# A change to a kernel

A Trainium2 kernel in raw Bass. Each change is traced through the code before it is run; then its result is given, and at the end why.

## The inputs

The reference program's inputs, by name, type and shape:

~~~text
L0_attn_x: float32 [2, 2048, 128]
L0_attn_sin: float32 [512, 8]
L0_attn_cos: float32 [512, 8]
L0_attn_decay: float32 [16, 2, 1]
L0_attn_Wq: float32 [128, 128]
L0_attn_Wv: float32 [128, 128]
L0_attn_Wo: float32 [128, 128]
L0_attn_Wg: float32 [128, 128]
L0_attn_ln_g: float32 [128]
L0_attn_ln_b: float32 [128]
L0_ffn_Wqkv: float32 [6, 128, 3072]
L0_ffn_q_scale: float32 [6, 64]
L0_ffn_k_scale: float32 [6, 64]
L0_ffn_Wo: float32 [6, 1024, 128]
L0_ffn_ln_g: float32 [6, 128]
L0_ffn_ln_b: float32 [6, 128]
L0_ffn_W1: float32 [6, 128, 682]
L0_ffn_b1: float32 [6, 682]
L0_ffn_W2: float32 [6, 341, 128]
L0_ffn_b2: float32 [6, 128]
L1_attn_Wq: float32 [128, 128]
L1_attn_Wk: float32 [128, 128]
L1_attn_Wv: float32 [128, 128]
L1_attn_Wo: float32 [128, 128]
L1_ffn_norm_weight: float32 [128]
L1_ffn_router_w: float32 [8, 128]
L1_ffn_sw1: float32 [128, 512]
L1_ffn_sb1: float32 [512]
L1_ffn_sw2: float32 [512, 128]
L1_ffn_sb2: float32 [128]
L1_ffn_ew1: float32 [8, 128, 512]
L1_ffn_eb1: float32 [8, 512]
L1_ffn_ew2: float32 [8, 512, 128]
L1_ffn_eb2: float32 [8, 128]
~~~

## The kernel

This version passes the check below. Parts that the changes do not touch are left out, as marked.

~~~python
import concourse.bass as bass
from concourse import mybir
from contextlib import ExitStack
def build_program(nc, t, out, scr, xkeep):
    fp32 = mybir.dt.float32
    bf16 = mybir.dt.bfloat16
    ALU = mybir.AluOpType
    ACT = mybir.ActivationFunctionType
    AX = mybir.AxisListType
    P = 128
    D = 128
    BATCH, SEQ = 2, 2048
    CH = 512
    NC = BATCH * SEQ // CH
    CB = SEQ // CH
    NBLK = CH // P
    WIN = 32
# ... lines 18 to 20 left out
    PAIRS = 8
    NB = NC * NBLK
    G = DEPTH * NB
    BB = SEQ // P
    PADC = WIN + 1
# ... lines 26 to 30 left out
    with ctx:
        def sb(name, shape, dt=fp32):
            return ctx.enter_context(nc.sbuf_tensor(name, shape, dt))
        def sem(name):
            return ctx.enter_context(nc.semaphore(name))
        X = sb("X", [P, NC * CH])
        XL = sb("XL", [P, BATCH, PADC + SEQ])
        XN = sb("XN", [P, BATCH, PADC + SEQ])
        TOK = sb("TOK", [P, NC * NBLK, P])
        XC = sb("XC", [P, NC * CH])
# ... lines 41 to 54 stand in the diff
        mhalf = sb("mhalf", [P, 2 * HEADS + 1])
        wA = sb("wA", [P, 4, D])
        vecA = sb("vecA", [P, 3])
# ... lines 58 to 64 left out
        kTb = sb("kTb", [P, 2, PAIRS * (WIN + P)])
        PTb = sb("PTb", [P, PAIRS * P])
        OTb = sb("OTb", [P, 2, PAIRS * P])
        V2 = sb("V2", [P, 4, CH])
        V3 = sb("V3", [P, 4, CH])
        W1S = [sb(f"w1{x}", [P, 2 * FF]) for x in range(2)]
        W2S = [sb(f"w2{x}", [P, 3, D]) for x in range(2)]
        FVS = [sb(f"fvec{x}", [P, 9]) for x in range(2)]
# ... lines 73 to 75 left out
        PB = [d[:, x * CH:(x + 1) * CH] for d in (D01, D23, D45, D67) for x in range(2)]
        ST2 = [d[:, :].rearrange("p (h n) -> p h n", h=2) for d in (D01, D67)]
        XS = TOK[:, :, :].rearrange("p a b -> p (a b)")
        S1, S2, EX, PN = [OTb[:, x // 2, (x % 2) * CH:(x % 2 + 1) * CH] for x in range(4)]
# ... lines 80 to 92 left out
        XSB, XHB = hh[:, 4, 384:512], hh[:, 5, 384:512]
        TS = [wA[:, 2 * x:2 * x + 2, :].rearrange("p a n -> p (a n)").rearrange("p (a d) -> p a d", d=DH) for x in range(2)]
        def chunk(buf, c):
            return buf[:, c * CH:(c + 1) * CH]
# ... lines 97 to 117 left out
        XR = RB
        QST = [r[:, :].bitcast(bf16) for r in (RA, X)]
        KST = [TOK[:, :, :].rearrange("p a b -> p (a b)").bitcast(bf16), XC[:, :].bitcast(bf16)]
        VALL = XL[:, :, :].rearrange("p a n -> p (a n)")[:, 0:NC * CH].rearrange("p (n f) -> p n f", f=D)
        OTOK = XN[:, :, :].rearrange("p a n -> p (a n)")[:, 0:NC * CH].rearrange("p (n f) -> p n f", f=D)
        SPL = hh[:, :, :].rearrange("p a n -> p (a n)").bitcast(bf16).rearrange("p (a q s n) -> p a q s n", a=2, q=2, s=3)
        REST = V2[:, :, :].rearrange("p (a q) n -> p a q n", q=2)
        CHUNKS = NG * CB
        PTE = [hh[:, 0:4, :], V2[:, :, :], V3[:, :, :]]
        PAIR = [D01, D23, D67]
        VG = [r[:, 0:GH * NT * 9].rearrange("p (h b f) -> p h b f", h=GH, f=9) for r in (qTb, PTb)]
        oTs = kTb[:, 0, 0:CH]
        NE = 8
        HF = 4
        mvec = sb("mvec", [P, 37])
        bias2 = sb("bias2", [9, D])
        routw = sb("routw", [P, NE])
        tri_e = sb("tri_e", [P, NE, NE])
        PR = sb("PR", [P, NC * NBLK, NE])
        CM = sb("CM", [P, NC * NBLK, NE + 1])
        RK = [sb(f"RK{i}", [P, NC * NBLK, NE]) for i in range(2)]
        XAB, SQB = [RK[0][:, :, :].rearrange("p a e -> p (a e)")[:, x * P:(x + 1) * P] for x in range(2)]
        CEN = [r[:, :, :].rearrange("p a e -> p (a e)")[:, x * P:(x + 1) * P] for r, x in ((RK[1], 0), (RK[1], 1), (PR, 0))]
# ... lines 141 to 148 stand in the diff
        SW2 = S2.rearrange("p (k n) -> p k n", k=HF)
        HB = [XC[:, 0:2048].rearrange("p (k n) -> p k n", k=HF), XC[:, 2048:4096].rearrange("p (k n) -> p k n", k=HF),
# ... lines 151 to 159 stand in the diff
            "normed", "scaled", "projA_ready", "scanned", "gated", "silu_ready", "gatedmul", "outA_ready", "x1_ready",
            "pads_zero", "attw_in0", "attw_in1", "qsb_in0", "qsb_in1", "tabs_ready", "ffw_in0", "ffw_in1", "zero_ready", "vw_zero", "vwin0", "vwin1",
            "xs0_ready", "xs_ready", "att_projq", "att_projk", "turnq", "turnk", "scored", "v_ready", "turnp", "pvdone", "y_ready",
# ... lines 163 to 165 left out
            "shift_f", "late3", "up01", "bank3_read", "var_f", "eps_f", "norm_f", "affine", "gelu", "hmul", "down",
            "layer_out",
            "w1att_in", "x2_ready", "c_proj", "c_hi", "c_rest", "c_mid", "c_low", "c_vcopy", "split_out0", "split_out1",
            "ones_ready", "sum_ones", "stacks_in0", "stacks_in1", "tri_ready", "vgroup",
# ... lines 170 to 178 stand in the diff
        assert len(FIRST) == ITEMS
        TOTAL = NG * ITEMS
        LAG = 22
# ... lines 182 to 188 left out
        UNIT_NO = {u: m for m, u in enumerate(UNITS)}
# ... lines 190 to 197 left out
        def diagonals(i):
            g, n = divmod(i, ITEMS)
            return g * NT + sum(kt >= 4 * c for c, kt in ITEM[:n + 1])
# ... lines 201 to 206 stand in the diff
                pe.wait_ge(s[src_sem], src_at(c))
                if c >= 2:
                    pe.wait_ge(s["centered"], k * NC + c - 1)
                pe.matmul(PB[c % 2][:, :], mean_w, src(c), start=True, stop=True).then_inc(s["mean_ready"], 1)
            for c in range(NC):
# ... lines 212 to 218 left out
                if c >= 1:
                    spread(pe, k, c - 1)
            spread(pe, k, NC - 1)
        def spread(pe, k, c):
# ... lines 223 to 230 left out
        def norm_vector(dve, k, src, dst, after=None, rms=False):
# ... lines 232 to 234 left out
            for c in range(NC):
# ... lines 236 to 241 left out
                else:
                    dve.tensor_scalar(var_s[:, c % 2, :], PB[2 + c % 2][:, 0:NBLK], EPS, None, ALU.add).then_inc(s["var_copied"], 1)
# ... lines 244 to 246 left out
        def norm_apply(dve, k, c, dst, after, rms):
# ... lines 248 to 251 left out
            else:
                dve.tensor_tensor(dst(c), dst(c), PB[c % 2][:, :], ALU.mult).then_inc(s["normed"], 1)
# ... lines 254 to 284 left out
        def _(sp):
            sp.dma_start(con[:, :], t["con"]).then_inc(s["const_in"], 16)
# ... lines 287 to 289 left out
            def layer_weights(l, piece):
                x = l % 2
                cols = slice(piece * 1024, piece * 1024 + 1024)
                if piece == 0:
# ... lines 294 to 299 left out
                    else:
                        sp.wait_ge(s["layer_out"], (l - 1) * NB)
                        sp.wait_ge(s["tabs_ready"], (l - 1) * NB)
                    sp.dma_start(QSB[x], t["qsb"][l].rearrange("p (a d) -> p a d", a=4)).then_inc(s[f"qsb_in{x}"], 16)
                sp.dma_start(WB[x][:, cols], t["watt"][l][:, cols]).then_inc(s[f"attw_in{x}"], 16)
                if piece == 3:
                    sp.dma_start(W1S[x][:, :], t["W1"][l]).then_inc(s[f"ffw_in{x}"], 16)
                    sp.dma_start(W2S[x][:, :, :], t["W2"][l]).then_inc(s[f"ffw_in{x}"], 16)
                    sp.dma_start(FVS[x][:, :], t["fvec"][l]).then_inc(s[f"ffw_in{x}"], 16)
# ... lines 309 to 327 left out
            sp.dma_start(xkeep, X[:, :]).then_inc(s["x_stored"], 16)
            for n in range(G):
                if n % NB in (10, 12, 14, 16):
# ... lines 331 to 333 left out
                    else:
                        sp.wait_ge(s["y_added"], (DEPTH - 1) * NB)
                        cols = slice(piece * 1024, piece * 1024 + 1024)
                        sp.dma_start(XR[:, cols], xkeep[:, cols]).then_inc(s["x_back"], 16)
                straddling_windows(n)
            sp.dma_start(mvec[:, :], t["mvec"]).then_inc(s["mvec_in"], 16)
# ... lines 340 to 377 left out
            sp.dma_start(EW1, t["ew1"].rearrange("e p n -> p e n")).then_inc(s["moew_in"], 16)
            sp.dma_start(EW2, t["ew2"]).then_inc(s["moew_in"], 16)
            sp.dma_start(SW1, t["sw1"]).then_inc(s["moew_in"], 16)
# ... lines 381 to 391 stand in the diff
            pool.memset(XN[:, :, 0:PADC], 0.0).then_inc(s["pads_zero"], 1)
            pool.memset(zero_w[:, :], 0.0).then_inc(s["zero_ready"], 1)
# ... lines 394 to 400 left out
            def att_pool(st):
# ... lines 402 to 414 left out
                if 0 <= st - 1 < G:
                    sh = SH[(st - 1) % 2].rearrange("p (a n) -> p a n", n=64)
                    pool.wait_ge(s["recip"], st)
                    pool.tensor_tensor(sh, sh, rr[:, :].unsqueeze(2).to_broadcast([P, HEADS, 64]), ALU.mult).then_inc(s["pnorm"], 1)
                if 0 <= st + 3 < G:
                    g = st + 3
                    pool.wait_ge(s["rotq"], g + 1)
                    pool.tensor_tensor(M1Q[st % 3], M1Q[st % 3], M2[:, 0:1024], ALU.add).then_inc(s["addq"], 1)
                    pool.wait_ge(s["rotk"], g + 1)
                    pool.tensor_tensor(M1K[st % 3], M1K[st % 3], M2[:, 1024:2048], ALU.add).then_inc(s["addk"], 1)
                if st + 4 < G:
                    scaled_tables(st + 4)
            def scaled_tables(g):
# ... lines 428 to 433 left out
                pool.tensor_tensor(TS[g % 2], TAB[:, :, n % BB, :], QSB[l % 2], ALU.mult).then_inc(s["tabs_ready"], 1)
# ... lines 435 to 469 left out
            def split_max(cg):
# ... lines 471 to 473 left out
                pool.tensor_scalar(nneg[:, :], mxa[:, :], -1.0, None, ALU.mult).then_inc(s["neg"], 1)
# ... lines 475 to 496 left out
            pool.memset(tri_e[:, :, :], 0.0).then_inc(s["rank_tri"], 1)
            pool.memset(CM[:, :, NE:NE + 1], 1.0).then_inc(s["rank_tri"], 1)
            pool.wait_ge(s["rank_tri"], 2)
            for e in range(1, NE):
                m = pool.memset(tri_e[:, e, 0:e], 1.0)
            m.then_inc(s["rank_tri"], 1)
        @block.scalar
        def _(act):
            norm_scalar(act, 0, lambda c: chunk(XC, c))
            for c in range(NC):
                act.wait_ge(s["projA_ready"], c + 1)
                act.activation(chunk(RB, c), PB[4 + c % 2][:, :], ACT.Silu).then_inc(s["silu_ready"], 1)
# ... lines 509 to 511 left out
            def first_input(c):
# ... lines 513 to 516 left out
                act.activation(XN[64:128, b, a0:a0 + CH], XL[64:128, b, a0 - 1:a0 - 1 + CH], ACT.Copy).then_inc(s["xs0_ready"], 1)
# ... lines 518 to 520 left out
            def gelu(b, f):
                fn = FT[f][1]
                return act.activation(GLB[0:fn, f, :], D23[0:fn, UP_AT[1][f]:UP_AT[1][f] + P], ACT.Gelu,
                                      bias=FVS[(b // NB) % 2][0:fn, 5 + f:6 + f])
            def att_scalar(st):
                ffn = ffn_of(st)
                if 0 <= st - 2 < G:
# ... lines 528 to 530 left out
                    act.activation(OTb[:, st % 2, :].rearrange("p (a r n) -> p a r n", a=PAIRS, r=2),
                                   D01[:, :].rearrange("p (r a n) -> p a r n", r=2, a=PAIRS), ACT.Copy)\
                       .then_inc(s["o_copied_tok"], 1)
                if 0 <= st < G:
# ... lines 535 to 538 left out
                    act.activation(qTb[:, :], D45[:, :], ACT.Copy).then_inc(s["qt_copied"], 1)
# ... lines 540 to 542 left out
                    act.activation(KT[st % 2][:, :, WIN:WIN + P], D67[:, :].rearrange("p (a n) -> p a n", a=PAIRS), ACT.Copy)\
                       .then_inc(s["kt_copied"], 1)
                    if st % BB:
                        act.wait_ge(s["kt_copied"], g)
                        act.activation(KT[st % 2][:, :, 0:WIN], KT[1 - st % 2][:, :, P:P + WIN], ACT.Copy, scale=carry_f)\
                           .then_inc(s["carried"], 1)
                    else:
# ... lines 550 to 555 stand in the diff
                    act.activation(sh, sh, ACT.Exp, scale=float(DH) ** 0.5).then_inc(s["exped"], 1)
                if st + 3 < G:
# ... lines 558 to 570 left out
                if "down" in ffn and ffn["down"] + NB < G:
# ... lines 572 to 574 left out
                    shifted(blk_cols(XN, b % NB), b).then_inc(s["xs_ready"], 1)
                if 0 <= st < G:
# ... lines 577 to 581 left out
                    for x in range(2):
                        act.wait_ge(s["v_ready"], 2 * g + x + 1)
                        act.activation(VW[st % 2][:, x, :], PB[6 + x % 2], ACT.Copy).then_inc(s["v_copied"], 1)
                if 0 <= st - 1 < G:
# ... lines 586 to 588 left out
                    for x in range(2):
                        act.wait_ge(s["turnp"], 2 * g + x + 1)
                        act.activation(PTb[:, x * CH:(x + 1) * CH], PB[6 + x], ACT.Copy).then_inc(s["pt_copied"], 1)
                if ffn and st <= G + 4:
                    act.wait_ge(s["late3"], st - 1)
                if "up" in ffn:
                    b = ffn["up"]
# ... lines 596 to 598 left out
                if "shift" in ffn:
# ... lines 600 to 602 left out
                    if b >= 3:
                        act.wait_ge(s["norm_f"], b - 2)
                    act.activation(SQB, D23[:, CEN_AT:CEN_AT + P], ACT.Square)
                    m = act.activation(CEN[b % 3], D23[:, CEN_AT:CEN_AT + P], ACT.Copy)
                if ffn and st <= G + 4:
                    m.then_inc(s["bank3_read"], 1)
                if "up" in ffn:
                    b = ffn["up"]
# ... lines 611 to 625 stand in the diff
                att_scalar(st)
            def load_keys(g):
                hg, p = divmod(g, 2)
# ... lines 629 to 635 left out
            norm_scalar(act, K_ATT, lambda c: chunk(XC, c))
            for c in range(NC):
# ... lines 638 to 640 left out
                for qk in range(2):
                    act.activation(SPL[:, c % 2, qk, 0, :], PB[(c % 2) * 3 + qk][:, :], ACT.Copy).then_inc(s["c_hi"], 1)
                act.activation(VALL[:, c * NBLK:(c + 1) * NBLK, :].rearrange("p b f -> p (b f)"),
                               PB[(c % 2) * 3 + 2][:, :], ACT.Copy).then_inc(s["c_vcopy"], 1)
                for qk in range(2):
                    act.wait_ge(s["c_rest"], 2 * c + qk + 1)
                    act.activation(SPL[:, c % 2, qk, 1, :], REST[:, c % 2, qk, :], ACT.Copy).then_inc(s["c_mid"], 1)
# ... lines 648 to 652 left out
            def exps(i):
# ... lines 654 to 658 left out
                for hp in range(2):
                    act.wait_ge(s["score2"], 2 * i + hp + 1)
                    act.activation(PTE[i % 3][:, 2 * hp:2 * hp + 2, 0:CH - r * P],
                                   pair_of(("S", i + LAG, hp))[:, :].rearrange("p (h n) -> p h n", h=2)[:, :, 0:CH - r * P],
                                   ACT.Exp, scale=float(HD) ** -0.5).then_inc(s["exp2"], 1)
            def copy_o(cg):
# ... lines 665 to 668 left out
                act.activation(oTs, PB[4], ACT.Copy).then_inc(s["o_copied"], 1)
# ... lines 670 to 681 left out
            for c in range(NC):
                act.wait_ge(s["oF_turned"], c + 1)
                act.activation(chunk(XS, c), PB[c % 2][:, :], ACT.Copy).then_inc(s["oF_copied"], 1)
            norm_scalar(act, K_MOE, lambda c: chunk(XC, c))
            act.wait_ge(s["moew_in"], 16 * 6)
# ... lines 687 to 720 stand in the diff
            m.then_inc(s["const_ready"], 1)
            for c in range(NC):
                dve.wait_ge(s["x_blocks"], c + 1)
                dve.tensor_copy(chunk(X, c), PB[c % 2][:, :]).then_inc(s["x_turned"], 1)
            norm_vector(dve, 0, lambda c: chunk(X, c), lambda c: chunk(XC, c))
            dve.wait_ge(s["wA_in"], 32)
            dve.wait_ge(s["x_blocks"], NC)
            for c in range(NC):
# ... lines 729 to 731 left out
                dve.tensor_tensor_scan(chunk(RA, c), vecA[:, 0:1].to_broadcast([P, CH]), PB[2 + c % 2][:, :],
                                       chunk(RA, c - 1)[:, CH - 1:CH] if c % CB else 0.0, ALU.mult, ALU.add)\
                   .then_inc(s["scanned"], 1)
                dve.wait_ge(s["scanned"], c + 1)
                dve.tensor_tensor(chunk(XS, c), chunk(RA, c), PB[c % 2][:, :], ALU.mult).then_inc(s["gated"], 1)
            def gate(c):
                dve.wait_ge(s["normed"], NC + c + 1)
                dve.tensor_scalar(chunk(XC, c), chunk(XC, c), vecA[:, 1:2], vecA[:, 2:3], ALU.mult, ALU.add)\
# ... lines 740 to 742 left out
                dve.tensor_tensor(chunk(XC, c), chunk(XC, c), chunk(RB, c), ALU.mult).then_inc(s["gatedmul"], 1)
            norm_vector(dve, 1, lambda c: chunk(XS, c), lambda c: chunk(XC, c), after=gate)
            for c in range(NC):
                dve.wait_ge(s["outA_ready"], c + 1)
                dve.tensor_tensor(chunk(X, c), chunk(X, c), PB[c % 2][:, :], ALU.add).then_inc(s["x1_ready"], 1)
            dve.wait_ge(s["x1_ready"], NC)
            norm_vector(dve, 2, lambda c: chunk(X, c), lambda c: inner(XL, c))
            def att_vector(st):
                ffn = ffn_of(st)
                if 0 <= st + 2 < G:
# ... lines 753 to 757 left out
                    dve.tensor_reduce(sums, SQH.rearrange("p (a d) -> p a d", d=DH), AX.X, ALU.add).then_inc(s["reduced"], 1)
# ... lines 759 to 773 left out
                if 0 <= st - 2 < G:
# ... lines 775 to 779 left out
                    else:
                        dve.wait_ge(s["xs_ready"], min(g + 2, G) - NB)
                    dve.tensor_tensor(blk_cols(XL, n), blk_cols(XL, n), D23[:, 0:P], ALU.add).then_inc(s["y_added"], 1)
# ... lines 783 to 789 left out
                if "down" in ffn:
# ... lines 791 to 795 left out
                    dve.scalar_tensor_tensor(blk_cols(XL, b % NB), D23[:, DOWN_AT:DOWN_AT + P], FVS[(b // NB) % 2][:, 8:9],
                                             blk_cols(XL, b % NB), ALU.add, ALU.add).then_inc(s["layer_out"], 1)
                    if b // NB == DEPTH - 1 and b % NB >= NB - NC:
# ... lines 799 to 802 left out
                        dve.tensor_tensor(chunk(XR, c), chunk(XR, c), inner(XL, c), ALU.add).then_inc(s["x2_ready"], 1)
# ... lines 804 to 834 left out
            def late_vector(st):
# ... lines 836 to 838 left out
                if "up" in ffn:
                    if ffn["up"] >= 1:
                        dve.wait_ge(s["down"], ffn["up"])
                    hidden(ffn["up"], 2)
                if "spread" in ffn:
                    b = ffn["spread"]
                    if b >= 1:
                        dve.wait_ge(s["affine"], b)
                    dve.tensor_tensor(XHB, CEN[b % 3], D23[:, SPREAD_AT:SPREAD_AT + P], ALU.mult).then_inc(s["norm_f"], 1)
                if "up" in ffn:
                    dve.wait_ge(s["gelu"], ffn["up"] + 1)
# ... lines 850 to 904 left out
            def store_o(cg):
# ... lines 906 to 912 left out
                dve.tensor_tensor(
                    OTOK[:, b * NT + 4 * c:b * NT + 4 * c + 4, hg * 32:hg * 32 + 32].rearrange("p b (h d) -> p b h d", h=GH),
                    tv[:, :, :, 0:8], o_inv[:, :].rearrange("p (b h) -> p b h", b=NBLK).unsqueeze(3).to_broadcast([P, NBLK, GH, 8]),
                    ALU.mult).then_inc(s["o_stored"], 1)
# ... lines 917 to 926 left out
            for c in range(NC):
                dve.wait_ge(s["out2"], c + 1)
                dve.tensor_tensor(chunk(XR, c), chunk(XR, c), PB[2 + c % 2][:, :], ALU.add).then_inc(s["x3_ready"], 1)
# ... lines 930 to 939 stand in the diff
            pe_ = PR[:, :, :].unsqueeze(3).to_broadcast([P, NC * NBLK, NE, NE])
            dve.tensor_tensor(CMPA, pj, pe_, ALU.is_gt).then_inc(s["rank_gt"], 1)
            dve.tensor_tensor(CMPB, pj, pe_, ALU.is_equal).then_inc(s["rank_eq"], 1)
            dve.wait_ge(s["rank_eq"], 1)
            dve.tensor_tensor(CMPB, CMPB, tri_e[:, :, :].unsqueeze(1).to_broadcast([P, NC * NBLK, NE, NE]), ALU.mult)\
               .then_inc(s["rank_eq"], 1)
            dve.wait_ge(s["rank_gt"], 1)
            dve.tensor_reduce(RK[0][:, :, :], CMPA, AX.X, ALU.add).then_inc(s["rank_sum1"], 1)
            dve.wait_ge(s["rank_eq"], 2)
            dve.tensor_reduce(RK[1][:, :, :], CMPB, AX.X, ALU.add).then_inc(s["rank_sum2"], 1)
            dve.wait_ge(s["rank_sum2"], 1)
            dve.tensor_tensor(RK[0][:, :, :], RK[0][:, :, :], RK[1][:, :, :], ALU.add).then_inc(s["rank"], 1)
            dve.wait_ge(s["rank"], 1)
            dve.scalar_tensor_tensor(RK[1][:, :, :], RK[0][:, :, :], 2.0, PR[:, :, :], ALU.is_lt, ALU.mult)\
               .then_inc(s["chosen"], 1)
            dve.wait_ge(s["chosen"], 1)
            dve.tensor_reduce(wsum[:, :], RK[1][:, :, :], AX.X, ALU.add).then_inc(s["wsum"], 1)
            dve.wait_ge(s["wsum"], 1)
            dve.tensor_scalar(wsum[:, :], wsum[:, :], 1e-6, None, ALU.add).then_inc(s["wsum"], 1)
            dve.wait_ge(s["wsum"], 2)
            dve.reciprocal(wsum[:, :], wsum[:, :]).then_inc(s["winv"], 1)
            dve.wait_ge(s["winv"], 1)
# ... lines 962 to 988 stand in the diff
                pe.wait_ge(s["oF_copied"], c + 1)
# ... lines 990 to 1011 stand in the diff
                if c >= 2:
                    pe.wait_ge(s["x_turned"], c - 1)
                for j in range(NBLK):
                    m = pe.transpose(PB[c % 2][:, j * P:(j + 1) * P], TOK[:, c * NBLK + j, :], ident)
                m.then_inc(s["x_blocks"], 1)
            pe.wait_ge(s["x_turned"], NC)
            norm_tensor(pe, 0, lambda c: chunk(X, c), "x_turned", lambda c: c + 1)
            pe.wait_ge(s["wA_in"], 32)
            for c in range(NC):
# ... lines 1021 to 1026 left out
                pe.matmul(PB[c % 2][:, :], wA[:, 0, :], chunk(XC, c), start=True, stop=True)
                pe.matmul(PB[2 + c % 2][:, :], wA[:, 1, :], chunk(XC, c), start=True, stop=True)
                pe.matmul(PB[4 + c % 2][:, :], wA[:, 2, :], chunk(XC, c), start=True, stop=True)\
                  .then_inc(s["projA_ready"], 1)
            pe.wait_ge(s["gated"], NC)
            norm_tensor(pe, 1, lambda c: chunk(XS, c), "gated", lambda c: c + 1)
            for c in range(NC):
# ... lines 1034 to 1036 left out
                pe.matmul(PB[c % 2][:, :], wA[:, 3, :], chunk(XC, c), start=True, stop=True).then_inc(s["outA_ready"], 1)
# ... lines 1038 to 1064 left out
            def ffn_early(st):
# ... lines 1066 to 1068 left out
                if ffn and st >= 5:
                    pe.wait_ge(s["norm_f"], min(st - 4, G))
# ... lines 1071 to 1080 left out
            def ffn_late(st):
# ... lines 1082 to 1089 left out
                if "up" in ffn:
                    pe.wait_ge(s["affine"], ffn["up"] + 1)
# ... lines 1092 to 1101 left out
                if "up" in ffn:
# ... lines 1103 to 1105 left out
                    up(ffn["up"], 1).then_inc(s["up01"], 1)
            def up(b, f):
                f0, fn = FT[f]
                for a in range(2):
                    m = pe.matmul(D23[0:fn, UP_AT[a][f]:UP_AT[a][f] + P], W1S[(b // NB) % 2][:, a * FF + f0:a * FF + f0 + fn],
                                  XAB, start=True, stop=True)
                return m
            def project_qk(st):
# ... lines 1114 to 1120 left out
                else:
                    pe.wait_ge(s["xs_ready"], g - NB + 1)
# ... lines 1123 to 1126 left out
                xb = blk_cols(XN, n)
# ... lines 1128 to 1138 left out
                for x in range(2):
                    m = pe.matmul(PB[2 + x], xb, WK[l % 2][:, x * CH:(x + 1) * CH], start=True, stop=True)
                m.then_inc(s["att_projk"], 1)
# ... lines 1142 to 1148 stand in the diff
                for p in range(PAIRS):
                    for r in range(NBLK):
                        for h in range(2):
                            hs = slice(64 * h, 64 * h + 64)
                            at = slot_of(h, r) * CH + p * 64
                            m = pe.matmul(D45[32 * r:32 * r + 32, at:at + 64], qTb[hs, p * P + 32 * r:p * P + 32 * r + 32],
                                          KT[g % 2][hs, p, 32 * r:32 * r + 64], start=False, stop=(p == PAIRS - 1),
                                          skip_group_check=True)
                m.then_inc(s["scored"], 1)
            def project_v(g):
                l, n = divmod(g, NB)
                pe.wait_ge(s["kt_copied"], g + 1)
                pe.matmul(PB[6], blk_cols(XN, n), WV[l % 2][0], start=True, stop=True).then_inc(s["v_ready"], 1)
                for q in range(2):
                    m = pe.matmul(PB[7][64 * q:64 * q + 64, :], blk_cols(XN, n, 0, 64 * (1 - q), 64), WV[l % 2][1],
# ... lines 1164 to 1260 left out
                sem_name, count = released_by(("S", i + LAG, hp))
# ... lines 1262 to 1321 left out
            for c in range(NC):
                if c >= 2:
                    pe.wait_ge(s["oF_copied"], c - 1)
                for b in range(NBLK):
                    m = pe.transpose(PB[c % 2][:, b * P:(b + 1) * P], OTOK[:, c * NBLK + b, :], ident)
                m.then_inc(s["oF_turned"], 1)
                if c:
                    out_c(c - 1)
# ... lines 1330 to 1341 stand in the diff
                for b in range(NBLK):
# ... lines 1343 to 1368 stand in the diff
    half = np.arange(0, dim, 2, dtype=f)
    inv = f(1.0) / np.power(f(10000.0), half / f(dim)).astype(f)
    tt = np.arange(seq, dtype=f)
    fr = (tt[:, None] * inv[None, :]).astype(f)
    base = ((half + f(0.4 * dim)) / f(1.4 * dim)).astype(f).astype(np.float64)
    power = ((np.arange(seq) % blk) - blk // 2) / (win // 2)
    sc = base[None, :] ** power[:, None]
    cos, sin = np.cos(fr.astype(np.float64)), np.sin(fr.astype(np.float64))
    def full(a, b):
        return np.concatenate([a, b], 1).reshape(seq // blk, blk, dim).transpose(1, 0, 2)
    tabs = np.stack([full(cos * sc, cos * sc), full(-sin * sc, sin * sc),
                     full(cos / sc, cos / sc), full(-sin / sc, sin / sc)], 1).astype(f).reshape(blk, 4 * seq // blk * dim)
# ... lines 1381 to 1396 stand in the diff
    a = {k: np.asarray(v) for k, v in i.items()}
    tabs, carry = rotary_tables(np)
    d = {"con": constants(np, carry), "tabs": tabs}
    d["x"] = a["L0_attn_x"].reshape(4096, 128)
    d["wA"] = np.stack([a["L0_attn_W" + n].T for n in "qvgo"], 1)
    d["vecA"] = np.stack([np.repeat(a["L0_attn_decay"][:, 1, 0], 8), a["L0_attn_ln_g"], a["L0_attn_ln_b"]], 1)
# ... lines 1403 to 1405 left out
    d["watt"] = np.concatenate([W[:, :, 0], W[:, :, 1], Wv[:, :, :, 0].reshape(6, 128, 512), Wv[:, :, :, 1].reshape(6, 128, 512),
# ... lines 1407 to 1409 left out
    d["qsb"] = np.repeat(np.concatenate([qs, sw(qs), ks, sw(ks)], 1)[:, None], 128, 1)
    d["W1"] = a["L0_ffn_W1"]
    W2 = np.zeros((6, 384, 128), np.float32)
    W2[:, :341] = a["L0_ffn_W2"]
    d["W2"] = W2.reshape(6, 3, 128, 128).transpose(0, 2, 1, 3)
    b1 = np.zeros((6, 2, 384), np.float32)
    b1[:, :, :341] = a["L0_ffn_b1"].reshape(6, 2, 341)
    b1 = b1.reshape(6, 6, 128).transpose(0, 2, 1)
    d["fvec"] = np.concatenate([a["L0_ffn_ln_g"][:, :, None], a["L0_ffn_ln_b"][:, :, None], b1,
# ... lines 1419 to 1429 left out
def kernel(**inputs):
# ... lines 1431 to 1440 left out
    xkeep = nc.dram_tensor("xkeep_dram", (128, 4096), _mybir.dt.float32, kind="Internal").ap()
# ... lines 1442 to 1444 left out
~~~

## The check

Each version is built for the chip and then run in the instruction-level simulator with its race detector on. The run must end, and the outputs must be finite and agree with the reference within bounds. A version can fail by a data race, a semaphore race, a deadlock, NaN or inf, wrong values, a read of memory that it has not written, or a refusal by the build. The simulator fills memory that was never written with NaN and refuses most reads of bytes that still belong to an earlier tile. The race detector takes semaphore waits and drains, with what follows from them, as order. Queue order serves between TensorE's matmuls and transposes, except in the row-tile case below; on another engine it does not order a compute instruction's write after an earlier compute instruction's read, whatever the distance. It also counts as data races, when nothing orders them, two engines on one PSUM bank and 32-partition quadrant, reads included; two matmuls from different row tiles of one tiling mode into one bank and quadrant; and two Pool instructions in which different Q7 cores both read or both write the same 16 partitions, the cores being counted from each operand's start partition. A wait on an engine's compute instruction covers its earlier compute instructions. Most reads of SBUF or PSUM bytes last written under another tensor's name are refused, padding included.

## Change 1, to the kernel above

~~~diff
--- before.py
+++ after.py
@@ -41,14 +41,16 @@
         RA = sb("RA", [P, NC * CH])
         RB = sb("RB", [P, NC * CH])
         SQ = sb("SQ", [P, 2, CH])
-        NCON = 128 + 128 + 128 + 1 + 128
+        NCON = 128 + 128 + 128 + 1 + 128 + 128
         con = sb("con", [P, NCON])
         ident = con[:, 0:128]
         mean_w = con[:, 128:256]
         center_w = con[:, 256:384]
         carry_f = con[:, 384:385]
         mask_f = con[:, 385:513]
+        spread_f = con[:, 513:641]
         ident_b = sb("ident_b", [P, P], bf16)
+        spread_b = sb("spread_b", [P, P], bf16)
         mask_b = sb("mask_b", [P, 2, CH], bf16)
         var_s = sb("var_s", [P, 2, NBLK])
         rstd = sb("rstd", [P, 2, NBLK])
@@ -141,8 +143,6 @@
         QSB = [r.rearrange("p (a d) -> p a d", d=DH) for r in
                (mxp[:, :, :, :].rearrange("p h q k -> p (h q k)"), CM[:, :, :].rearrange("p a e -> p (a e)")[:, 0:4 * DH])]
         wsum = sb("wsum", [P, NC * NBLK])
-        cmc = sb("cmc", [P, NBLK, NE + 1])
-        cmT = kTb[0:9, 1, 0:CH]
         EW1 = RA[:, :].rearrange("p (e n) -> p e n", e=NE)
         EW2 = X[:, :].rearrange("p (e k n) -> p e k n", e=NE, k=HF)
         SW1 = S1
@@ -151,9 +151,10 @@
               V2[:, :, :]]
         CMPA = hh[:, 0:4, :].rearrange("p a n -> p (a n)").rearrange("p (t e j) -> p t e j", e=NE, j=NE)
         CMPB = V2[:, :, :].rearrange("p a n -> p (a n)").rearrange("p (t e j) -> p t e j", e=NE, j=NE)
-        XTOK = OTOK
-        ACC = EX.rearrange("p (b n) -> p b n", b=NBLK)
-        OUTB = PN.rearrange("p (b n) -> p b n", b=NBLK)
+        GT = XN[:, :, :].rearrange("p a n -> p (a n)")[0:NE + 1, 0:NC * CH]
+        GB = XL[:, :, :].rearrange("p a n -> p (a n)")[:, 0:NE * CH].rearrange("p (e n) -> p e n", e=NE)
+        FB = [EX, PN]
+        OUTB = [V3[:, x, :] for x in range(2)]
         s = {n: sem(n) for n in (
             "const_in", "const_ready", "x_in", "x_stored", "x_back", "wA_in", "tables_in", "x_blocks", "x_turned",
             "mean_ready", "centered", "squared", "var_ready", "var_copied", "rstd_ready", "spread_ready",
@@ -170,9 +171,10 @@
             "score1", "max1", "max_all", "neg", "neg_hi", "neg_rest", "neg_mid", "neg_low", "neg_turned", "neg_copied",
             "neg_rows0", "neg_rows1", "score2", "exp2", "masked", "pv2", "o_zero", "o_copied", "o_turned", "o_inv", "o_stored",
             "oF_turned", "oF_copied", "out2", "x3_ready",
-            "moew_in", "mvec_in", "xtok_turned", "xtok_copied", "logits", "probs", "rank_gt", "rank_eq", "rank_tri",
+            "moew_in", "mvec_in", "logits", "probs", "rank_gt", "rank_eq", "rank_tri",
             "rank_sum1", "rank_sum2", "rank", "chosen", "wsum", "winv", "comb",
-            "comb_cur", "comb_turned", "comb_copied", "up2", "relu_a", "relu_v", "down2", "acc2", "stored")}
+            "comb_turned", "comb_copied", "gt_out", "gate_in0", "gate_in1", "up2", "relu", "gated_h", "down2",
+            "acc_done", "fin", "fin_turned", "out_copied", "stored0", "stored1")}
         ITEM = [(c, kt) for c in range(CB) for kt in range(4 * c + 4)]
         ITEMS = len(ITEM)
         FIRST = [(qt, kc) for qt in range(NT) for kc in range(qt // 4 + 1)]
@@ -201,6 +203,20 @@
         def chunk_end(at):
             g, n = divmod(at, ITEMS)
             return g * CB + ENDS.index(n + 1) if at >= 0 and g < NG and n + 1 in ENDS else None
+        EXPERTS = [(0, 0), (1, 0), (2, 0)]
+        for ec in range(NC):
+            for ef in range(1, NE + 1):
+                EXPERTS.append((ec, ef))
+                if ef == 3 and 3 <= ec + 2 < NC:
+                    EXPERTS.append((ec + 2, 0))
+        NX = len(EXPERTS)
+        GATES = [(0, 2), (2, NE)]
+        LAST_OF = {ec: n for n, (ec, ef) in enumerate(EXPERTS) if ef == NE}
+        TURN_AT = {2: 0, 4: 1, 5: 2, 6: 3, 7: 4, 8: 5, 9: 6, 10: 7}
+        FIN_AT = {n + 1: ec for ec, n in LAST_OF.items()}
+        OUT_AT = {n + (3 if ec < NC - 1 else 1): ec for ec, n in LAST_OF.items()}
+        def gated_before(n):
+            return sum(ef > 0 for _, ef in EXPERTS[:n])
         block = ctx.enter_context(nc.Block())
         def norm_tensor(pe, k, src, src_sem, src_at):
             for c in range(NC):
@@ -381,11 +397,17 @@
             sp.dma_start(SW2, t["sw2"]).then_inc(s["moew_in"], 16)
             sp.dma_start(bias2[:, :], t["bias2"]).then_inc(s["moew_in"], 16)
             sp.dma_start(routw[:, :], t["routw"]).then_inc(s["moew_in"], 16)
-            out_v = out.rearrange("(c b p) d -> c p b d", p=P, b=NBLK)
-            with sp.Fori(0, NC) as c:
-                sp.wait_ge(s["acc2"], c * (NE + 1) + NE + 1 + 3)
-                sp.dma_start(out_v[bass.ds(c, 1)].rearrange("a p b d -> (a p) b d"), OUTB).then_inc(s["stored"], 16)
-            sp.wait_ge(s["stored"], 16 * NC + 1)
+            for c in range(NC):
+                sp.wait_ge(s["comb_copied"], c + 1)
+                sp.dma_start(xkeep[0:NE, c * CH:(c + 1) * CH], GT[0:NE, c * CH:(c + 1) * CH]).then_inc(s["gt_out"], 16)
+                sp.wait_ge(s["gt_out"], 16 * (c + 1))
+                for p, (e0, e1) in enumerate(GATES):
+                    if c:
+                        sp.wait_ge(s["gated_h"], HF * ((c - 1) * NE + e1))
+                    sp.dma_start(GB[:, e0:e1, :], xkeep[e0:e1, c * CH:(c + 1) * CH].unsqueeze(0).to_broadcast([P, e1 - e0, CH]))\
+                      .then_inc(s[f"gate_in{p}"], 16)
+            for p in range(2):
+                sp.wait_ge(s[f"stored{p}"], 16 * NC // 2)
         @block.gpsimd
         def _(pool):
             pool.memset(XL[:, :, 0:PADC], 0.0).then_inc(s["pads_zero"], 1)
@@ -550,6 +572,15 @@
                         act.wait_ge(s["zero_ready"], 1)
                         act.activation(KT[st % 2][:, :, 0:WIN], zero_w[:, :].unsqueeze(1).to_broadcast([P, PAIRS, WIN]), ACT.Copy)\
                            .then_inc(s["carried"], 1)
+                if "up" in ffn:
+                    b = ffn["up"]
+                    fv = FVS[(b // NB) % 2]
+                    act.wait_ge(s["norm_f"], b + 1)
+                    if b >= 1:
+                        act.wait_ge(s["up01"], b)
+                    if b % NB == 0:
+                        act.wait_ge(s[f"ffw_in{(b // NB) % 2}"], 48 * (b // NB // 2 + 1))
+                    act.activation(XAB, XHB, ACT.Identity, scale=fv[:, 0:1], bias=fv[:, 1:2]).then_inc(s["affine"], 1)
                 if 0 <= st - 1 < G:
                     sh = SH[(st - 1) % 2]
                     act.wait_ge(s["shifted"], st)
@@ -611,15 +642,6 @@
                     act.wait_ge(s["up01"], b + 1)
                     gelu(b, 0)
                     gelu(b, 1).then_inc(s["gelu"], 1)
-                if "spread" in ffn:
-                    b = ffn["spread"]
-                    fv = FVS[(b // NB) % 2]
-                    act.wait_ge(s["norm_f"], b + 1)
-                    if b >= 1:
-                        act.wait_ge(s["up01"], b)
-                    if b % NB == 0:
-                        act.wait_ge(s[f"ffw_in{(b // NB) % 2}"], 48 * (b // NB // 2 + 1))
-                    act.activation(XAB, XHB, ACT.Identity, scale=fv[:, 0:1], bias=fv[:, 1:2]).then_inc(s["affine"], 1)
             for c in range(NC):
                 first_input(c)
             for st in range(-3, G + 7):
@@ -687,34 +709,33 @@
             act.wait_ge(s["logits"], 1)
             act.activation(PR[:, :, :].rearrange("p a e -> p (a e)"), PB[6][:, 0:NC * NBLK * NE], ACT.Sigmoid)\
                .then_inc(s["probs"], 1)
-            act.sem_inc(s["relu_a"], 2)
-            with act.Fori(0, NC) as c:
-                for f in range(NE + 1):
-                    it = c * (NE + 1) + f
-                    act.wait_ge(s["down2"], it + 1)
-                    for j in (0, 2):
-                        act.wait_ge(s["up2"], it * HF + j + 1)
-                        act.activation(HB[f % 3][:, j, :], PB[j][:, :], ACT.Relu, bias=mvec[:, f * HF + j:f * HF + j + 1])\
-                           .then_inc(s["relu_a"], 1)
+            out_v = out.rearrange("(c b p) d -> c p b d", p=P, b=NBLK)
+            for n in range(NX + 3):
+                if n < NX:
+                    f = EXPERTS[n][1]
+                    if n >= 3:
+                        act.wait_ge(s["down2"], n - 2)
+                    for j in range(HF):
+                        act.wait_ge(s["up2"], n * HF + j + 1)
+                        act.activation(HB[n % 3][:, j, :], PB[j][:, :], ACT.Relu, bias=mvec[:, f * HF + j:f * HF + j + 1])\
+                           .then_inc(s["relu"], 1)
+                if n in TURN_AT:
+                    c = TURN_AT[n]
+                    act.wait_ge(s["comb_turned"], c + 1)
+                    act.activation(GT[:, c * CH:(c + 1) * CH], PB[7][0:NE + 1, :], ACT.Copy).then_inc(s["comb_copied"], 1)
+                if n in OUT_AT:
+                    c = OUT_AT[n]
+                    act.wait_ge(s["fin_turned"], c + 1)
+                    if c >= 2:
+                        act.wait_ge(s[f"stored{c % 2}"], 16 * (c // 2))
+                    act.activation(OUTB[c % 2], PB[7][:, :], ACT.Copy).then_inc(s["out_copied"], 1)
+                    act.wait_ge(s["out_copied"], c + 1)
+                    act.dma_start(out_v[c], OUTB[c % 2].rearrange("p (b n) -> p b n", b=NBLK)).then_inc(s[f"stored{c % 2}"], 16)
         @block.vector
         def _(dve):
-            def add_expert(c, f):
-                it = c * (NE + 1) + f
-                dve.wait_ge(s["down2"], it + 1 + 3)
-                dve.wait_ge(s["acc2"], it + 3)
-                yb = PB[4 + f % 3][:, :].rearrange("p (b n) -> p b n", b=NBLK)
-                if f == 0:
-                    dve.tensor_tensor(ACC, yb, XTOK[:, bass.ds(c * NBLK, NBLK), :], ALU.add).then_inc(s["acc2"], 1)
-                    return
-                if f == NE:
-                    dve.wait_ge(s["stored"], 16 * c + 1)
-                for b in range(NBLK):
-                    m = dve.scalar_tensor_tensor((OUTB if f == NE else ACC)[:, b, :], yb[:, b, :], cmc[:, b, f - 1:f],
-                                                 ACC[:, b, :], ALU.mult, ALU.add)
-                m.then_inc(s["acc2"], 1)
-            dve.sem_inc(s["stored"], 1)
             dve.wait_ge(s["const_in"], 16)
             dve.tensor_copy(ident_b[:, :], ident)
+            dve.tensor_copy(spread_b[:, :], spread_f)
             for v in range(2):
                 m = dve.tensor_copy(mask_b[:, v, :].rearrange("p (b n) -> p b n", b=PAIRS),
                                     mask_f[:, v * 64:(v + 1) * 64].unsqueeze(1).to_broadcast([P, PAIRS, 64]))
@@ -930,10 +951,6 @@
             dve.wait_ge(s["x3_ready"], NC)
             dve.wait_ge(s["mvec_in"], 16)
             norm_vector(dve, K_MOE, lambda c: chunk(XR, c), lambda c: chunk(XC, c), rms=True)
-            for c in range(NC):
-                dve.wait_ge(s["xtok_turned"], c + 1)
-                dve.tensor_copy(XTOK[:, c * NBLK:(c + 1) * NBLK, :].rearrange("p b f -> p (b f)"), PB[4 + c % 2][:, :])\
-                   .then_inc(s["xtok_copied"], 1)
             dve.wait_ge(s["probs"], 1)
             dve.wait_ge(s["rank_tri"], 3)
             pj = PR[:, :, :].unsqueeze(2).to_broadcast([P, NC * NBLK, NE, NE])
@@ -962,27 +979,19 @@
             dve.tensor_tensor(CM[:, :, 0:NE], RK[1][:, :, :], wsum[:, :].unsqueeze(2).to_broadcast([P, NC * NBLK, NE]),
                               ALU.mult).then_inc(s["comb"], 1)
             dve.wait_ge(s["comb"], 1)
-            dve.sem_inc(s["relu_v"], 2)
-            dve.sem_inc(s["acc2"], 3)
-            dve.sem_inc(s["comb_copied"], 1)
-            dve.sem_inc(s["comb_cur"], 1)
-            with dve.Fori(0, NC) as c:
-                dve.wait_ge(s["comb_turned"], c + 1)
-                dve.wait_ge(s["acc2"], c * (NE + 1) + 3)
-                dve.tensor_copy(cmc[:, :, :], CM[:, bass.ds(c * NBLK, NBLK), :]).then_inc(s["comb_cur"], 1)
-                dve.wait_ge(s["comb_turned"], c + 2)
-                dve.wait_ge(s["down2"], c * (NE + 1) + 3)
-                dve.tensor_copy(cmT, PB[7][0:9, :]).then_inc(s["comb_copied"], 1)
-                for f in range(NE + 1):
-                    it = c * (NE + 1) + f
-                    dve.wait_ge(s["down2"], it + 1)
-                    for j in (1, 3):
-                        dve.wait_ge(s["up2"], it * HF + j + 1)
-                        dve.tensor_scalar(HB[f % 3][:, j, :], PB[j][:, :], mvec[:, f * HF + j:f * HF + j + 1], 0.0,
-                                          ALU.add, ALU.max).then_inc(s["relu_v"], 1)
-                    if f:
-                        add_expert(c, f - 1)
-                add_expert(c, NE)
+            for n in range(NX + 1):
+                if n < NX and EXPERTS[n][1]:
+                    c, f = EXPERTS[n]
+                    dve.wait_ge(s["gate_in0" if f <= 2 else "gate_in1"], 16 * (c + 1))
+                    for j in range(HF):
+                        dve.wait_ge(s["relu"], n * HF + j + 1)
+                        dve.tensor_tensor(HB[n % 3][:, j, :], HB[n % 3][:, j, :], GB[:, f - 1, :], ALU.mult).then_inc(s["gated_h"], 1)
+                if n in FIN_AT:
+                    c = FIN_AT[n]
+                    dve.wait_ge(s["acc_done"], c + 1)
+                    if c >= 2:
+                        dve.wait_ge(s["fin_turned"], c - 1)
+                    dve.tensor_tensor(FB[c % 2], chunk(XR, c), PB[4 + c % 3][:, :], ALU.add).then_inc(s["fin"], 1)
         @block.tensor
         def _(pe):
             def out_c(c):
@@ -990,22 +999,46 @@
                 if c >= 2:
                     pe.wait_ge(s["x3_ready"], c - 1)
                 pe.matmul(PB[2 + c % 2][:, :], wC[:, 3, :], chunk(XS, c), start=True, stop=True).then_inc(s["out2"], 1)
-            def second_layer(c, f):
-                it = c * (NE + 1) + f
-                pe.wait_ge(s["relu_a"], 2 * it + 4)
-                pe.wait_ge(s["relu_v"], 2 * it + 4)
-                pe.wait_ge(s["acc2"], it + 1)
+            def expert_up(n):
+                c, f = EXPERTS[n]
+                w = SW1 if f == 0 else EW1[:, f - 1, :]
+                for j in range(HF):
+                    if n:
+                        pe.wait_ge(s["relu"], (n - 1) * HF + j + 1)
+                    pe.matmul(PB[j][:, :], w[:, j * P:(j + 1) * P], chunk(XS, c), start=True, stop=True).then_inc(s["up2"], 1)
+            def expert_down(n):
+                c, f = EXPERTS[n]
                 w = SW2 if f == 0 else EW2[:, f - 1]
-                if f == 0:
-                    pe.wait_ge(s["comb_copied"], c + 2)
+                if f == 0 and c >= 3:
+                    pe.wait_ge(s["fin"], c - 2)
+                for k in range(HF):
+                    if f == 0:
+                        pe.wait_ge(s["relu"], n * HF + k + 1)
+                    else:
+                        pe.wait_ge(s["gated_h"], HF * gated_before(n) + k + 1)
+                    m = pe.matmul(PB[4 + c % 3][:, :], w[:, k, :], HB[n % 3][:, k, :], start=(f == 0 and k == 0), stop=False,
+                                  skip_group_check=True)
+                m.then_inc(s["down2"], 1)
+                if f == NE:
+                    pe.wait_ge(s["comb_copied"], c + 1)
+                    pe.matmul(PB[4 + c % 3][:, :], bias2[:, :], GT[:, c * CH:(c + 1) * CH], start=False, stop=True,
+                              skip_group_check=True).then_inc(s["acc_done"], 1)
+            def turn_gates(c):
+                pe.wait_ge(s["comb"], 1)
+                if c:
+                    pe.wait_ge(s["comb_copied"], c)
                 for b in range(NBLK):
-                    for k in range(HF):
-                        m = pe.matmul(PB[4 + f % 3][:, b * P:(b + 1) * P], HB[f % 3][:, k, b * P:(b + 1) * P], w[:, k, :],
-                                      start=(k == 0), stop=(k == HF - 1 and f > 0))
-                    if f == 0:
-                        m = pe.matmul(PB[4][:, b * P:(b + 1) * P], cmT[:, b * P:(b + 1) * P], bias2[:, :],
-                                      start=False, stop=True)
-                m.then_inc(s["down2"], 1)
+                    m = pe.transpose(PB[7][0:NE + 1, b * P:(b + 1) * P], CM[:, c * NBLK + b, :], ident)
+                m.then_inc(s["comb_turned"], 1)
+            def turn_out(c):
+                pe.wait_ge(s["fin"], c + 1)
+                if c:
+                    pe.wait_ge(s["out_copied"], c)
+                else:
+                    pe.wait_ge(s["comb_copied"], NC)
+                for b in range(NBLK):
+                    m = pe.transpose(PB[7][:, b * P:(b + 1) * P], FB[c % 2][:, b * P:(b + 1) * P], ident)
+                m.then_inc(s["fin_turned"], 1)
             pe.wait_ge(s["const_in"], 16)
             pe.wait_ge(s["x_in"], 16)
             for c in range(NC):
@@ -1142,7 +1175,8 @@
             def scores(g):
                 pe.wait_ge(s["qt_copied"], g + 1)
                 for x in range(2):
-                    pe.matmul(PB[4 + x], ident_b[:, :], mask_b[:, 0 if g % BB == 0 else 1, :], start=True, stop=False,
+                    rows = slice(64 * x, 64 * x + 64)
+                    pe.matmul(PB[4 + x], spread_b[rows, :], mask_b[rows, 0 if g % BB == 0 else 1, :], start=True, stop=False,
                               skip_group_check=True)
                 pe.wait_ge(s["kt_copied"], g + 1)
                 pe.wait_ge(s["carried"], g + 1)
@@ -1330,12 +1364,6 @@
             out_c(NC - 1)
             pe.wait_ge(s["x3_ready"], NC)
             norm_tensor(pe, K_MOE, lambda c: chunk(XR, c), "x3_ready", lambda c: c + 1)
-            for c in range(NC):
-                if c >= 2:
-                    pe.wait_ge(s["xtok_copied"], c - 1)
-                for b in range(NBLK):
-                    m = pe.transpose(PB[4 + c % 2][:, b * P:(b + 1) * P], XR[:, c * CH + b * P:c * CH + (b + 1) * P], ident)
-                m.then_inc(s["xtok_turned"], 1)
             pe.wait_ge(s["moew_in"], 16 * 6)
             for c in range(NC):
                 pe.wait_ge(s["normed"], K_MOE * NC + c + 1)
@@ -1343,26 +1371,16 @@
                     n = c * NBLK + b
                     m = pe.matmul(PB[6][:, n * NE:(n + 1) * NE], XS[:, n * P:(n + 1) * P], routw[:, :], start=True, stop=True)
             m.then_inc(s["logits"], 1)
-            pe.wait_ge(s["comb"], 1)
-            pe.wait_ge(s["xtok_copied"], NC)
-            pe.sem_inc(s["comb_turned"], 1)
-            pe.sem_inc(s["down2"], 3)
-            with pe.Fori(0, NC) as c:
-                pe.wait_ge(s["comb_cur"], c + 2)
-                pe.wait_ge(s["comb_copied"], c + 1)
-                for b in range(NBLK):
-                    m = pe.transpose(PB[7][0:9, b * P:(b + 1) * P], cmc[:, b, :], ident)
-                m.then_inc(s["comb_turned"], 1)
-                for f in range(NE + 1):
-                    it = c * (NE + 1) + f
-                    for j in range(HF):
-                        pe.wait_ge(s["relu_a" if j % 2 == 0 else "relu_v"], 2 * it + j // 2 + 1)
-                        w = SW1 if f == 0 else EW1[:, f - 1, :]
-                        pe.matmul(PB[j][:, :], w[:, j * P:(j + 1) * P], XS[:, bass.ds(c * CH, CH)], start=True, stop=True)\
-                          .then_inc(s["up2"], 1)
-                    if f:
-                        second_layer(c, f - 1)
-                second_layer(c, NE)
+            pe.wait_ge(s["probs"], 1)
+            for n in range(NX + 3):
+                if n < NX:
+                    expert_up(n)
+                if 1 <= n <= NX:
+                    expert_down(n - 1)
+                if n in TURN_AT:
+                    turn_gates(TURN_AT[n])
+                if n in OUT_AT:
+                    turn_out(OUT_AT[n])
 def rotary_tables(np):
     f = np.float32
     dim, seq, blk, win = 64, 2048, 128, 32
@@ -1381,16 +1399,18 @@
     carry = np.tile(np.concatenate([base, base]) ** (blk / (win // 2)), 2).astype(f)
     return tabs, carry
 def constants(np, carry):
-    con = np.zeros((128, 513), np.float32)
+    con = np.zeros((128, 641), np.float32)
     con[:, 0:128] = np.eye(128)
     con[:, 128:256] = 1.0 / 128
     con[:, 256:384] = np.eye(128) - 1.0 / 128
     con[:, 384] = carry
+    row, tok = np.arange(128)[:, None] % 64, np.arange(128)[None, :]
+    con[:, 513:641] = row == np.where(tok < 32, tok, 32 + tok % 32)
     r = np.arange(128)[:, None] % 32
     kk = np.arange(64)[None, :] - 32
     ok = (kk <= r) & (kk >= r - 32)
     con[:, 449:513] = np.where(ok, 0.0, -1e25)
-    first = ok & ~((np.arange(128)[:, None] < 32) & (kk < 0))
+    first = ok & ~((np.arange(128)[:, None] % 64 < 32) & (kk < 0))
     con[:, 385:449] = np.where(first, 0.0, -1e25)
     return con
 def lay_out(np, i):
~~~

### Trace

1. The hunks, in order.
- Constants: `con` grows from 513 to 641 columns. `spread_f = con[:, 513:641]` and bf16 `spread_b` are added.
- `cmc` and `cmT` go away.
- `XTOK` and `ACC` go away. `GT` (XN, rows 0:9), `GB` (XL), `FB` (EX, PN) and `OUTB` (V3) come in.
- Semaphores: `xtok_turned`, `xtok_copied`, `comb_cur`, `relu_a`, `relu_v`, `acc2` and `stored` leave. `gt_out`, `gate_in0/1`, `relu`, `gated_h`, `acc_done`, `fin`, `fin_turned`, `out_copied` and `stored0/1` enter.
- Schedule lists: `EXPERTS`, `GATES`, `TURN_AT`, `FIN_AT`, `OUT_AT`.
- SP: gates go through `xkeep` rows 0:8 and are broadcast into `GB`.
- ACT: the affine moves from "spread" to "up". The expert ReLUs all move to ACT, with the copies out of bank 7 and the output DMA.
- DVE: it now multiplies `HB` by the gate and adds the residual.
- PE: mask matmuls take 64 rows. The expert loop is unrolled, and the wait on `comb` before it becomes a wait on `probs`.
- Host: `con` has the spread matrix, and the first-block mask uses `% 64`.

2. Mask values. `spread_f[row, tok]` is 1 where `row % 64` equals tok for tok < 32, else `32 + tok % 32`. Token 5 picks row 5, the special first sub-block. Token 70 picks row 38, whose `r` is 6 and whose `first` equals `ok`; 70 % 32 is 6. Rows 64..127 repeat rows 0..63 through `% 64`, so the half with x=1 gives the same sums. `spread_b` is written by DVE after `const_in`, ahead of the instruction carrying `const_ready`. The values hold.

3. Row tiles in `scores`. The mask for bank 4 comes from rows 0:64, for bank 5 from rows 64:128, so the two do not share a bank. Score matmuls then write bank `slot_of(h, r)` in quadrant r from row tile h. Could a mask matmul and a score matmul from different row tiles meet in one bank and quadrant? `slot_of` is left out. The mask output spans 128 partitions and the score output 32, so the tiling modes differ, and the check names one tiling mode. This stays open and weak.

4. Moved affine. At "up" b, ACT waits `norm_f >= b + 1` and `up01 >= b`, then writes `XAB`. PE waits `affine >= b + 1` before `up`. DVE at "spread" b waits `affine >= b` before overwriting `XHB`. The steps in `ffn_of` are left out; if spread leads up by one step, affine b-1 falls in the same ACT step and nothing in it needs spread b. No cycle appears in the printed lines.

5. Expert list by hand. Entries 0, 1, 2 are (0,0), (1,0), (2,0). Chunk 0's experts 1..8 are entries 3..10. Chunk 1 begins at 11, with (3,0) inserted at 14, and (1,8) is 19. NX is 72. `LAST_OF[0]` is 10, `FIN_AT[11]` is 0, `OUT_AT[13]` is 0; the last is `LAST_OF[7]` = 71, with fin and out both at 72, inside the ranges 73 and 75.

6. Possible deadlock: `expert_down(14)` has c=3 and waits `fin >= 1`. DVE reaches fin 0 at n=11 after gating entry 11, and `acc_done` 1 comes from PE at its n=11. Gating entry 11 needs gate 0 of chunk 1. SP issues it after `gated_h >= 4*2` and `comb_copied >= 2`, and turn 1 stands at n=4. The counts advance.

7. Gates. `GB` for chunk c, piece 0 waits `gated_h >= 4*((c-1)*8 + 2)`, which is expert 2 of the previous chunk, the last reader of slots 0 and 1. Piece 1 waits for expert 8. Each gate semaphore has one DMA in flight, since the previous count had to arrive before those `gated_h` values. SP waits `gt_out` before reading `xkeep` back, as the Trainium skill demands: same-queue placement does not order a DMA that reads another's bytes. `xkeep` was read back into XR before x2, which lies ahead of `comb`. These close.

8. PSUM. ACC banks are 4 + c % 3, with one full-width `start=True` at f=0, k=0, then accumulation to `bias2`. Bank 6 is first used for c=2 after `probs`, so the logits have been read. Bank 7: `turn_out(0)` waits `comb_copied >= 8`, and later ones wait `out_copied`. `OUTB` reuse waits `stored{c%2} >= 16*(c//2)`. These close.

9. `HB` reuse between experts. ACT at n waits `down2 >= n - 2` only `if n >= 3`, which covers down(n-3), the last reader of slot n % 3. For n = 0, 1, 2 there is no such wait. Who last touched those three slots? Slots 0 and 1 are XC; PE waited `normed` for all chunks before `logits`, which covers DVE's earlier XC work in the printed order. Slot 2 is `V2[:, :, :]`.

10. V2 in the ranking. `CMPB` is a view of V2: the line reads `CMPB = V2[:, :, :].rearrange(...)`. DVE, after `probs` and `rank_tri`, writes `CMPB` with `is_equal`, rewrites it with the `tri_e` product, and reads it in `dve.tensor_reduce(RK[1][:, :, :], CMPB, ...)`, which increments `rank_sum2`. So the ranking owns all 2048 columns of V2 until `rank_sum2` reaches 1. Does ACT's entry 2 come after that?

11. Following PE: `pe.wait_ge(s["probs"], 1)`, then n=0: up(0). n=1: up(1), down(0). n=2: up(2), down(1), and only then `turn_gates(0)`, whose first line is `pe.wait_ge(s["comb"], 1)`. up(2) waits `relu` 5..8, from ACT's entry 1. down(0) and down(1) wait `relu` 1..4 and 5..8. None of these depends on DVE's ranking. In the removed code `pe.wait_ge(s["comb"], 1)` stood before the whole loop and gave that order.

12. Following ACT: it makes `probs` itself, then runs entries 0, 1, 2. Entry 2, j=0 waits `up2 >= 9` and writes `HB[2][:, 0, :]`, columns 0:512 of V2. `comb_turned` is waited for only after entry 2's four ReLUs, as `TURN_AT[2]`. So no chain leads from any `CMPB` access to that write, nor back: DVE's ranking waits on none of `up2` or `relu`. Both streams start at `probs`. DVE has CMPA, two CMPB passes and two reductions over 2048 fp32 elements. The Trainium skill gives about 2.3 µs for a `tensor_tensor` of that size and puts `tensor_reduce` at the 1× rate, so the spans plausibly overlap too. That is a write against unordered writes and a read of the same SBUF bytes.

13. Other places in the same window. `CMPA` is in hh, which no expert writes. `GB` and `GT` are written only after `comb`. RK, PR and CM are not touched by entries 0..2. Only V2 is shared.

14. Weighing. The V2 overlap has no ordering wait on any schedule, so a race detector working from waits should report it as soon as entry 2 and the ranking have both run. The row-tile question of step 3 is only possible and rests on an unseen line; it would also be a data race. Damaged ranks and hidden values could follow, but the race is met first. The forecast is a data race on V2 between ACT's ReLU into `HB[2]` and DVE's `CMPB` work.

Verdict before the run: it fails with a data race (chance of passing: 4 in 100).

### Result

The version failed with a data race.

~~~text
RaceCondition: Single-core race (core 0)
WRITE(V2) without proper synchronization with prior op READ(V2) which is DVE instruction #4642, but this WRITE is only synchronized with DVE instructions through #4637.
Prior Instruction I-29316 : DVE TensorReduce wait:S[rank_eq]>=2 out=[dt.float32@RK1_set:[[256, 128], [1, 256]]] in=[dt.float32@V2_set:[[2048, 128], [8, 256], [1, 8]]] op=AluOpType.add axis=AxisListType.X  update:S[rank_sum2]++1
Current Instruction I-17082 : ACT Activation wait:S[up2]>=9 out=[dt.float32@V2_set:[[2048, 128], [1, 512]]] in=[dt.float32@D01_set:[[1024, 128], [1, 512]], dt.float32@mvec_set:[[37, 128], [1, 1]], 1, 0] func=ActivationFunctionType.Relu  update:S[relu]++1
~~~

## Trying a fix

Steps 9 to 12 found this: I-17082, waiting `up2` >= 9, is ACT's entry 2, j = 0, writing `HB[2]`; I-29316 (DVE #4642) is the reduction of `CMPB` that raises `rank_sum2`. ACT knows DVE only through #4637, so entry 2 needs that count.

~~~diff
--- before.py
+++ after.py
@@ -716,4 +716,6 @@
                     if n >= 3:
                         act.wait_ge(s["down2"], n - 2)
+                    if n == 2:
+                        act.wait_ge(s["rank_sum2"], 1)
                     for j in range(HF):
                         act.wait_ge(s["up2"], n * HF + j + 1)
~~~

`rank_sum2` >= 1 covers the last read of `CMPB` and the DVE writes before it, and ACT's later V2 writes follow behind this wait. No deadlock arises: the ranking waits on `probs` and `rank_tri`, never on `up2` or `relu`, and the count rises once, to 1. Entries 0 and 1 still run beside the ranking. The main risk is a second fault in the unrolled expert loop or gate path, where the printed counts recount cleanly. Chance of passing: 88 in 100.

The patched version passed the check.

The run confirms that one wait on `rank_sum2` before entry 2 clears the report and deadlocks nothing; the patched version was not run on a chip. It cures the fault: the ReLU follows the reduction. It gives up the overlap of entry 2, and of ACT's work behind it, with the ranking up to that reduction; entries 0 and 1 keep theirs. The same wait on PE before `expert_up(2)` would also serve, through `up2`.

## Why change 1 failed

The rule is the check's: a write on one engine after a read on another needs an order made by waits or drains, and V2 is the same bytes under either view. Before the change `pe.wait_ge(s["comb"], 1)` stood ahead of the expert loop, so every `up2` followed the whole ranking.

A chip would be exposed too: the engines run independently, and unsynchronised access to the same memory is a real hazard by the Trainium skill. Wrong ranks could follow if the ReLU landed between the last write of `CMPB` and the reduction's read (not run).

The trace in hindsight. Steps 9 to 12 decided it, and they hold; the pair named in step 12 includes the one reported.

Step 3 rested on the unprinted `slot_of`, step 4 on the unprinted `ffn_of`; the pass of the patched version, which keeps both hunks, shows that the check raises nothing there. Step 12's overlap in time was an estimate; the report needs only the missing order.

To carry over. When a wait before a loop is weakened so that the loop starts sooner, list every buffer the first trips write or read and check whether work the old wait covered still uses those bytes, possibly under another view, with a write on at least one side, or, in PSUM, whether another engine still uses that bank and 32-partition quadrant, reads included; here they are `CMPB` and `HB[2]`.
